# A change to a kernel

A Trainium2 kernel in Tile for eight cores. Each change is traced through the code before it is run; then its result is given, and at the end why.

## The inputs

From the reference program:

~~~python
kernel_name = 'mk_cond_resid_d2_seqx_r4_64bf8c'
~~~

The reference program's inputs, by name, type and shape, before any split over the cores:

~~~text
x: bfloat16 [16, 256, 512]
cond_2048: bfloat16 [16, 512]
L0_cond_W_emb: bfloat16 [512, 1024]
L0_cond_b_emb: bfloat16 [1024]
L0_cond_g_norm: bfloat16 [512]
L0_cond_W_qkv: bfloat16 [512, 1536]
L0_cond_g_q: bfloat16 [32]
L0_cond_g_k: bfloat16 [32]
L0_cond_W_out: bfloat16 [512, 512]
L1_cond_W_ih: bfloat16 [512, 1536]
L1_cond_W_hh: bfloat16 [512, 1536]
L1_cond_b_ih: bfloat16 [1536]
L1_cond_b_hh: bfloat16 [1536]
~~~

## The kernel

This version passes the check below.

~~~python
import concourse.bass as bass
import concourse.tile as tile
from concourse import mybir
AF = mybir.ActivationFunctionType
ALU = mybir.AluOpType
AX = mybir.AxisListType
BF = mybir.dt.bfloat16
F32 = mybir.dt.float32
ET = mybir.EngineType
T = 256
BLK = 64
BLOCKS = [(0, 32), (32, 32), (64, 64), (128, 64), (192, 64)]
OUTS = [(0, 64), (64, 64), (128, 64), (192, 48), (240, 16)]
PE_ORDER = [(1, 1), (1, 0), (1, 3), (0, 0), (0, 1), (3, 1), (0, 2), (2, 1), (3, 0), (3, 3), (2, 3), (2, 0), (0, 3), (3, 2), (1, 2), (2, 2)]
TWIN = (2, 3)
REP = 20
def input_shard_spec():
    b = ("core_a", "core_b", "hbm")
    return {"x": (b, None, None), "cond_2048": (b, None)}
def plan_scan(order, steps, tau=25.0):
    stream = [(t, k, m) for t in range(steps) for (k, m) in order]
    seen = []
    for k, m in order:
        if m not in seen:
            seen.append(m)
    loads = [(t, m) for t in range(steps) for m in seen]
    h_av = {(0, k): 0.0 for k in range(4)}
    free = {(t, m): 0.0 for m in range(4) for t in range(1 + (m in TWIN))}
    begun, count = set(), {}
    act_q, dve_q, plan = [(0.0, (0, 3, m), "cp", 0, m) for m in range(4)], [], []
    pe = act = dve = 0.0
    i = 0
    def soonest(q, at):
        return min((((max(x[0], at), x[1]), x) for x in q), default=None)
    while True:
        moved = False
        while i < len(stream):
            t, k, m = stream[i]
            if (t, k) not in h_av or ((t, m) not in begun and (t, m) not in free):
                break
            due = max(pe, h_av[(t, k)])
            for x in loads[:6]:
                if x == (t, m) or (x[0] <= t and x in free and max(pe, free[x]) + tau <= due + 3):
                    at = max(pe, free[x])
                    plan.append((at, "id", x[0], x[1], 0))
                    begun.add(x)
                    pe = at + tau
            loads = [x for x in loads[:8] if x not in begun] + loads[8:]
            at = max(pe, h_av[(t, k)])
            plan.append((at, "mm", t, m, k))
            pe = at + 3 * tau
            count[(t, m)] = count.get((t, m), 0) + 1
            if count[(t, m)] == 4:
                act_q.append((at + 2 * tau + 199, (t, 1, m), "sig", t, m))
            i += 1
            moved = True
        ca, cd = soonest(act_q, act), soonest(dve_q, dve)
        if ca is None and cd is None:
            if not moved:
                break
            continue
        if cd is None or (ca is not None and ca[0][0] <= cd[0][0]):
            at, x = ca[0][0], ca[1]
            act_q.remove(x)
            op, t, m = x[2:]
            plan.append((at, op, t, m, 0))
            act = at + DUR[op]
            if op == "sig":
                dve_q.append((at + 206, (t, 1, m), "s1", t, m))
            elif op == "tanh":
                dve_q.append((at + 206, (t, 0, m), "s2", t, m))
                free[(t + 1 + (m in TWIN), m)] = at + 216
        else:
            at, x = cd[0][0], cd[1]
            dve_q.remove(x)
            op, t, m = x[2:]
            plan.append((at, op, t, m, 0))
            dve = at + DUR[op]
            if op == "s1":
                act_q.append((at + 196, (t, 0, m), "tanh", t, m))
            else:
                h_av[(t + 1, m)] = at + 210
                if t + 1 < steps:
                    act_q.append((at + 200, (t + 1, 3, m), "cp", t + 1, m))
    return sorted(plan, key=lambda x: x[0])
DUR = {"id": 25.0, "mm": 75.0, "sig": 54, "tanh": 53, "cp": 95, "s1": 61, "s2": 61}
ENG = {"id": "PE", "mm": "PE", "sig": "ACT", "tanh": "ACT", "cp": "ACT", "s1": "DVE", "s2": "DVE"}
def fill_gaps(plan, chains):
    busy = {e: [] for e in ("PE", "ACT", "DVE")}
    for at, op, t, m, k in plan:
        busy[ENG[op]].append((at, at + DUR[op]))
    gaps = {}
    for e, iv in busy.items():
        g = [[b[0], c[0]] for b, c in zip([(0, iv[0][0])] + iv, iv) if False]
        for p, q in zip(iv, iv[1:]):
            if q[0] - p[1] > 20:
                g.append([p[1], q[0]])
        g.append([iv[-1][1], 1e12])
        gaps[e] = g
    ptr = {e: 0 for e in gaps}
    placed = []
    turn = 0
    for start, items in chains:
        end = []
        if items[0][0] == "PE":
            start = max(start, turn)
        for eng, dur, deps, emit in items:
            ready = max([start] + [end[i] + lat for i, lat in deps])
            if eng == "FREE":
                end.append(ready + dur)
                placed.append((ready, emit))
                continue
            i = ptr[eng]
            while True:
                lo, hi = gaps[eng][i]
                at = max(lo, ready)
                if at + dur <= hi:
                    break
                i += 1
            ptr[eng] = i
            gaps[eng][i][0] = at + dur
            placed.append((at, emit))
            end.append(at + dur)
        if items[0][0] == "PE":
            turn = max(end) + 250
    return placed
def kernel(tc, ins, outs):
    nc = tc.nc
    out = outs[0]
    V, S, P, G = nc.vector, nc.scalar, nc.tensor, nc.gpsimd
    def mm(o, l, r, start, stop, **kw):
        P.matmul(o, l, r, start=start, stop=stop, skip_group_check=True, **kw)
    with tc.sbuf_pool(name="keep", bufs=1) as kp:
        xt = kp.tile([128, 4, 512], BF, name="xt")
        nc.sync.dma_start(out=xt[:], in_=ins["x"].rearrange("b (h p) d -> p (b h) d", p=128))
        S.preload_act_table_set("natural_log_exp_and_others")
        ident = kp.tile([128, 128], BF, name="ident")
        rows = kp.tile([48, 128], BF, name="rows")
        G.memset(rows[:], 0.0)
        G.memset(ident[:], 0.0)
        G.affine_select(out=ident[:], in_=ident[:], compare_op=ALU.not_equal, fill=1.0, base=0,
                        pattern=[[-1, 128]], channel_multiplier=1)
        whh = kp.tile([128, 4, 12, 128], BF, name="whh")
        wih = kp.tile([128, 4, 12, 128], BF, name="wih")
        wout = kp.tile([128, 4, 512], BF, name="wout")
        x1 = kp.tile([128, 4, T, 2], BF, name="x1")
        gi = kp.tile([128, T, 4, 10], BF, name="gi")
        hist = kp.tile([128, T, 4, 6], BF, name="hist")
        h0 = kp.tile([128, 4, 2], BF, name="h0")
        vec = kp.tile([128, 48], F32, name="vec")
        bsum = kp.tile([128, 12], F32, name="bsum")
        oT = kp.tile([128, 4, 512], BF, name="oT")
        with tc.sbuf_pool(name="pro", bufs=1) as pr, tc.sbuf_pool(name="work", bufs=3) as wk, \
                tc.psum_pool(name="bkp", bufs=4) as bp, tc.psum_pool(name="scp", bufs=2) as sp:
            def bank(name, dt=F32, cols=512, rows=128):
                return bp.tile([rows, cols], dt, name=name, tag="bk")
            wemb = pr.tile([128, 4, 1024], BF, name="wemb")
            nc.scalar.dma_start(out=wemb[:], in_=ins["L0_cond_W_emb"].rearrange("(k p) c -> p k c", p=128))
            nc.sync.dma_start(out=rows[36:44, :], in_=ins["cond_2048"].rearrange("b (g p) -> (b g) p", p=128))
            nc.sync.dma_start(out=rows[24:32, :], in_=ins["L0_cond_b_emb"].rearrange("(g p) -> g p", p=128))
            nc.sync.dma_start(out=rows[32:36, :], in_=ins["L0_cond_g_norm"].rearrange("(g p) -> g p", p=128))
            nc.scalar.dma_start(out=rows[44:45, :].rearrange("a (r d) -> a r d", r=4),
                        in_=ins["L0_cond_g_q"].rearrange("(a r d) -> a r d", a=1, r=1).to_broadcast([1, 4, 32]))
            nc.scalar.dma_start(out=rows[45:46, :].rearrange("a (r d) -> a r d", r=4),
                        in_=ins["L0_cond_g_k"].rearrange("(a r d) -> a r d", a=1, r=1).to_broadcast([1, 4, 32]))
            nc.scalar.dma_start(out=rows[0:12, :], in_=ins["L1_cond_b_ih"].rearrange("(g p) -> g p", p=128))
            nc.scalar.dma_start(out=rows[12:24, :], in_=ins["L1_cond_b_hh"].rearrange("(g p) -> g p", p=128))
            wqkv = pr.tile([128, 4, 1536], BF, name="wqkv")
            for j in range(3):
                nc.sync.dma_start(out=wqkv[:, :, 512 * j:512 * j + 512],
                                  in_=ins["L0_cond_W_qkv"][:, 512 * j:512 * j + 512].rearrange("(k p) c -> p k c", p=128))
            nc.sync.dma_start(out=wout[:], in_=ins["L0_cond_W_out"].rearrange("(k p) c -> p k c", p=128))
            nc.sync.dma_start(out=wih[:], in_=ins["L1_cond_W_ih"].rearrange("(k p) (g c) -> p k g c", p=128, g=12))
            nc.sync.dma_start(out=whh[:], in_=ins["L1_cond_W_hh"].rearrange("(k p) (g c) -> p k g c", p=128, g=12))
            blk = pr.tile([128, 8, 32], BF, name="blk")
            G.memset(blk[:], 1.0 / 32)
            G.affine_select(out=blk[:], in_=blk[:], compare_op=ALU.is_ge, fill=0.0, base=0,
                            pattern=[[128, 8], [-32, 32]], channel_multiplier=1)
            G.affine_select(out=blk[:], in_=blk[:], compare_op=ALU.is_ge, fill=0.0, base=31,
                            pattern=[[-128, 8], [32, 32]], channel_multiplier=-1)
            spread = pr.tile([32, 8, 4, 32], BF, name="spread")
            G.memset(spread[:], 0.0)
            G.affine_select(out=spread[:], in_=spread[:], compare_op=ALU.not_equal, fill=1.0, base=0,
                            pattern=[[-4, 8], [-1, 4], [0, 32]], channel_multiplier=1)
            sel = pr.tile([128, 128], BF, name="sel")
            G.memset(sel[:], 0.0)
            for g in range(4):
                G.memset(sel[32 * g:32 * g + 1, :], 1.0)
            ones = pr.tile([128, 32], BF, name="ones")
            G.memset(ones[:], 1.0)
            mts = []
            for i in range(3):
                mt = pr.tile([128, 2, 128], BF, name=f"mt{i}")
                G.memset(mt[:], 0.0)
                mts.append(mt)
            tv = bank("tv", BF, 128)
            P.transpose(tv[:, 0:48], rows[:], ident[0:48, 0:48])
            V.tensor_copy(vec[:], tv[:, 0:48])
            condT = pr.tile([128, 4, 2], BF, name="condT")
            V.tensor_copy(condT[:], vec[:, 36:44].rearrange("p (b k) -> p k b", b=2))
            ss = pr.tile([128, 4], F32, name="ss")
            junk = pr.tile([128, 512], BF, name="junk")
            for i in range(4):
                S.activation(junk[:], xt[:, i, :], AF.Square, accum_out=ss[:, i:i + 1])
            rs = pr.tile([128, 4], F32, name="rs")
            V.tensor_scalar(rs[:], ss[:], 1.0 / 512, 1e-6, ALU.mult, ALU.add)
            S.activation(rs[:], rs[:], AF.Ln)
            S.activation(rs[:], rs[:], AF.Exp, scale=-0.5)
            xs = pr.tile([128, 4, 512], BF, name="xs")
            for i in range(4):
                V.tensor_scalar(xs[:, i, :], xt[:, i, :], rs[:, i:i + 1], None, ALU.mult)
            em = bank("em", F32, 16)
            for c in range(8):
                for k in range(4):
                    mm(em[:, 2 * c:2 * c + 2], wemb[:, k, 128 * c:128 * c + 128], condT[:, k, :], c == 0 and k == 0, k == 3)
            e1 = pr.tile([128, 8, 2], F32, name="e1")
            V.tensor_tensor(e1[:], em[:].rearrange("p (c b) -> p c b", b=2), vec[:, 24:32].unsqueeze(2).to_broadcast([128, 8, 2]), ALU.add)
            aa = pr.tile([128, 4, 2], F32, name="aa")
            V.scalar_tensor_tensor(aa[:], e1[:, 0:4, :], 1.0, vec[:, 32:36].unsqueeze(2).to_broadcast([128, 4, 2]), ALU.add, ALU.mult)
            xn = pr.tile([128, 4, 512], BF, name="xn")
            for k in range(4):
                xp = bank("xp", BF)
                for i in range(4):
                    P.transpose(xp[:, 128 * i:128 * i + 128], xs[:, i, 128 * k:128 * k + 128], ident[:])
                V.tensor_scalar(xn[:, k, 0:256], xp[:, 0:256], aa[:, k, 0:1], e1[:, 4 + k, 0:1], ALU.mult, ALU.add)
                S.activation(xn[:, k, 256:512], xp[:, 256:512], AF.Identity, bias=e1[:, 4 + k, 1:2], scale=aa[:, k, 1:2])
            gq = pr.tile([128, 2], F32, name="gq")
            V.tensor_scalar(gq[:, 0:1], vec[:, 44:45], 32.0 ** -0.5, None, ALU.mult)
            V.tensor_copy(gq[:, 1:2], vec[:, 45:46])
            V.tensor_copy(h0[:], condT[:])
            V.tensor_tensor(bsum[:, 0:8], vec[:, 0:8], vec[:, 12:20], ALU.add)
            V.tensor_scalar(bsum[:, 4:8], bsum[:, 4:8], -1.0, None, ALU.mult)
            V.tensor_copy(bsum[:, 8:12], vec[:, 8:12])
            G.memset(gi[:, :, :, 4:10:3], 0.0)
            for m in range(4):
                G.tensor_copy(gi[:, :, m, 5:9:3], vec[:, 20 + m:21 + m].unsqueeze(1).to_broadcast([128, T, 2]))
            for k in range(4):
                G.tensor_scalar(wih[:, k, 4:8, :], wih[:, k, 4:8, :], -1.0, None, ALU.mult)
            for k in range(4):
                G.tensor_scalar(whh[:, k, 4:8, :], whh[:, k, 4:8, :], -1.0, None, ALU.mult)
            qraw = pr.tile([128, 8, 512], BF, name="qraw")
            sq = pr.tile([128, 8, 512], BF, name="sq")
            qk = pr.tile([128, 8, 512], BF, name="qk")
            vt = pr.tile([128, 4, 512], BF, name="vt")
            def project(c):
                pq = bank("pq")
                for k in range(4):
                    mm(pq[:], wqkv[:, k, 128 * c:128 * c + 128], xn[:, k, :], k == 0, k == 3)
                V.tensor_copy(qraw[:, c, :], pq[:])
                S.activation(sq[:, c, :], pq[:], AF.Square)
            def values(i):
                pv = bank("pv")
                for k in range(4):
                    mm(pv[:], xn[:, k, 128 * i:128 * i + 128], wqkv[:, k, 1024:1536], k == 0, k == 3)
                S.activation(vt[:, i, :], pv[:], AF.Copy)
            def norms(cs):
                nrm = bank("nrm", F32, 512, 32)
                for n, c in enumerate(cs):
                    mm(nrm[:], blk[:, c, :], sq[:, c, :], n == 0, n == len(cs) - 1)
                rq = wk.tile([32, 512], F32, name="rq")
                rqb = wk.tile([32, 512], BF, name="rqb")
                V.tensor_scalar(rq[:], nrm[:], 1e-6, None, ALU.add)
                S.activation(rq[:], rq[:], AF.Ln)
                S.activation(rqb[:], rq[:], AF.Exp, scale=-0.5)
                return rqb
            def normed(c, rqb):
                pb = bank("pb")
                mm(pb[:], spread[:, c].rearrange("p a b -> p (a b)"), rqb[:], True, True)
                V.scalar_tensor_tensor(qk[:, c, :], qraw[:, c, :], gq[:, c // 4:c // 4 + 1], pb[:], ALU.mult, ALU.mult)
            def scores(u):
                b, c = u
                mt = mts[(4 * b + c) % 3]
                t0 = b * 256
                for pair in range(2):
                    sc = sp.tile([128, 2, 2, 256], F32, name="sc", tag="sc")
                    for j in range(2):
                        for gg in range(2):
                            g = 2 * pair + gg
                            r = slice(32 * g, 32 * g + 32)
                            mm(sc[:, gg, j, :], qk[r, c, t0 + 128 * j:t0 + 128 * j + 128], qk[r, 4 + c, t0:t0 + 256], True, True,
                               tile_position=(32 * g, 0))
                    V.tensor_reduce(mt[:, :, 64 * pair:64 * pair + 33:32], sc[:].rearrange("p g j k -> p j g k"), AX.X, ALU.max)
                return mt
            def attend(u, mt):
                b, c = u
                t0 = b * 256
                mtp = bank("mtp", BF, 256)
                for j in range(2):
                    P.transpose(mtp[:, 128 * j:128 * j + 128], mt[:, j, :], ident[:])
                nm = wk.tile([128, 256], BF, name="nm")
                S.activation(nm[:], mtp[:], AF.Copy, scale=-1.0)
                sts = [bank("st") for _ in range(4)]
                for kt in range(2):
                    for g in range(4):
                        r = slice(32 * g, 32 * g + 32)
                        mm(sts[g][:, 256 * kt:256 * kt + 256], qk[r, 4 + c, t0 + 128 * kt:t0 + 128 * kt + 128], qk[r, c, t0:t0 + 256],
                           kt == 0, False, tile_position=(32 * g, 0))
                    for g in range(4):
                        r = slice(32 * g, 32 * g + 32)
                        mm(sts[g][:, 256 * kt:256 * kt + 256], sel[r, :], nm[r, :], False, True, tile_position=(32 * g, 0))
                pes = []
                for g in range(4):
                    pe = wk.tile([128, 2, 256], BF, name="pe", tag=f"pe{g}")
                    S.activation(pe[:].rearrange("p a b -> p (a b)"), sts[g][:], AF.Exp)
                    pes.append(pe)
                return pes
            def combine(u, pes):
                b, c = u
                t0 = b * 256
                op = bank("op")
                for kt in range(2):
                    for g in range(4):
                        h = slice(128 * c + 32 * g, 128 * c + 32 * g + 32)
                        mm(op[32 * g:32 * g + 32, 0:256], vt[:, 2 * b + kt, h], pes[g][:, kt, :], kt == 0, False,
                           tile_position=(0, 32 * g))
                for kt in range(2):
                    for g in range(4):
                        mm(op[32 * g:32 * g + 32, 256:512], ones[:], pes[g][:, kt, :], False, kt == 1,
                           tile_position=(0, 32 * g))
                den = wk.tile([128, 256], F32, name="den")
                S.activation(den[:], op[:, 256:512], AF.Ln)
                S.activation(den[:], den[:], AF.Exp, scale=-1.0)
                V.tensor_tensor(oT[:, c, t0:t0 + 256], op[:, 0:256], den[:], ALU.mult)
            for c in (0, 4, 1, 5):
                project(c)
            ra = norms((0, 4, 1, 5))
            for c in (2, 6, 3, 7):
                project(c)
            for c in (0, 4, 1, 5):
                normed(c, ra)
            rz = norms((2, 6, 3, 7))
            units = [(0, 0), (1, 0), (0, 1), (1, 1), (0, 2), (1, 2), (0, 3), (1, 3)]
            mq = {}
            mq[0] = scores(units[0])
            for i in range(4):
                values(i)
            for c in (2, 6, 3, 7):
                normed(c, rz)
            pend = None
            for n, u in enumerate(units):
                if n + 1 < 8:
                    mq[n + 1] = scores(units[n + 1])
                pes = attend(u, mq[n])
                if pend:
                    combine(*pend)
                pend = (u, pes)
            combine(*pend)
        with tc.sbuf_pool(name="rec", bufs=1) as rp, tc.sbuf_pool(name="ow", bufs=2) as ow, \
                tc.psum_pool(name="rps", bufs=1) as rps, tc.psum_pool(name="tps", bufs=1) as tps, \
                tc.psum_pool(name="gps", bufs=1) as gps:
            warm = rp.tile([128, 1], F32, name="warm")
            rb = [rp.tile([128, 12], F32, name=f"rb{m}") for m in range(4)]
            dd = [rp.tile([128, 6], F32, name=f"dd{m}") for m in range(4)]
            ps = [[rps.tile([128, 512], F32, name=f"ps{m}_{i}") for i in range(1 + (m in TWIN))] for m in range(4)]
            def hcol(t, k):
                return h0[:, k, :] if t == 0 else hist[:, t - 1, k, 2::3]
            cnt = {}
            def emit(op, t, m, k):
                p, r = ps[m][t % len(ps[m])], rb[m]
                if op == "id":
                    mm(p[:, 0:10], ident[:], gi[:, t, m, :], True, False)
                elif op == "mm":
                    c = cnt[(t, m)] = cnt.get((t, m), 0) + 1
                    wide = p[:, 0:16 * REP].rearrange("p (r e) -> p r e", e=16)
                    for g, o in ((0, slice(0, 2)), (1, slice(2, 4)), (2, slice(5, 9, 3))):
                        if c == 4 and g == 2:
                            mm(p[:, o], whh[:, k, 4 * g + m, :], hcol(t, k), False, True)
                        else:
                            mm(wide[:, :, o], whh[:, k, 4 * g + m, :], hcol(t, k).unsqueeze(1).to_broadcast([128, REP, 2]), False, c == 4)
                elif op == "sig":
                    S.activation(r[:, 2:12:3], p[:, 0:4], AF.Sigmoid)
                elif op == "s1":
                    V.tensor_tensor_scan(p[:, 10:16], r[:, 0:6], p[:, 4:10], 0.0, ALU.mult, ALU.add)
                elif op == "cp":
                    S.activation(dd[m][:].rearrange("p (b e) -> p b e", b=2)[:, :, 0:3:2],
                                 hcol(t, m).unsqueeze(2).to_broadcast([128, 2, 2]), AF.Copy)
                elif op == "tanh":
                    S.activation(dd[m][:, 1:6:3], p[:, 12:16:3], AF.Tanh)
                else:
                    V.tensor_tensor_scan(hist[:, t, m, :], r[:, 6:12], dd[m][:], 0.0, ALU.mult, ALU.add)
            def gates_chain(t0, nt):
                items = []
                hold = {}
                half, off = t0 // 128, t0 % 128
                def add(eng, dur, deps, fn):
                    items.append((eng, dur, deps, fn))
                    return len(items) - 1
                def xmm(m, kind, i):
                    def fn():
                        if m == 0 and kind == "x" and i == 0:
                            hold["px"] = gps.tile([128, 4, 2, nt], F32, name="px", tag="gp")
                        px = hold["px"]
                        if kind == "x":
                            mm(px[:, m, i, :], xt[:, 2 * i + half, 128 * m:128 * m + 128], ident[:, off:off + nt], m == 0 and i == 0, False)
                        elif kind == "w":
                            mm(px[:, m], wout[:, i, 128 * m:128 * m + 128],
                               oT[:, i, :].rearrange("p (b t) -> p b t", b=2)[:, :, t0:t0 + nt], False, False)
                        else:
                            mm(px[:, m], ident[:], oT[:, m, :].rearrange("p (b t) -> p b t", b=2)[:, :, t0:t0 + nt], False, True)
                    return fn
                def xev(m):
                    def fn():
                        V.tensor_copy(x1[:, m, t0:t0 + nt, :].rearrange("p t b -> p b t"), hold["px"][:, m])
                    return fn
                def gmm(m, g, k):
                    def fn():
                        if g == 0 and k == 0:
                            hold[m] = gps.tile([128, 3, 2 * nt], F32, name="pg", tag="gp")
                        mm(hold[m][:, g], wih[:, k, 4 * g + m, :], x1[:, k, t0:t0 + nt].rearrange("p t b -> p (t b)"), g == 0 and k == 0, k == 3)
                    return fn
                def gev(m, g):
                    def fn():
                        o = gi[:, t0:t0 + nt, m, 2 * g:2 * g + 2] if g < 2 else gi[:, t0:t0 + nt, m, 6:10:3]
                        src = hold[m][:, g].rearrange("p (t b) -> p t b", b=2)
                        bias = bsum[:, 4 * g + m:4 * g + m + 1]
                        V.tensor_scalar(o, src, bias, None, ALU.add)
                    return fn
                wide = 2 * nt / 1.2
                last = None
                ev = []
                for m in range(4):
                    for i in range(2):
                        last = add("PE", max(wide / 2, 27), [], xmm(m, "x", i))
                    for i in range(4):
                        last = add("PE", max(wide, 27), [], xmm(m, "w", i))
                    last = add("PE", max(wide, 27), [], xmm(m, "o", 0))
                for m in range(4):
                    ev.append(add("DVE", 80 + 2 * nt / 0.96, [(last, 240)], xev(m)))
                done = []
                for m in range(4):
                    for g in range(3):
                        for k in range(4):
                            li = add("PE", max(wide, 27), [(ev[3], 250)] + [(d, 250) for ds in done for d in ds], gmm(m, g, k))
                    ds = []
                    for g in range(3):
                        ds.append(add("DVE", 80 + 2 * nt / 0.96, [(li, 240)], gev(m, g)))
                    done.append(ds)
                return items
            def out_chain(t0, nt):
                items = []
                hold = {}
                def adds(m):
                    def fn():
                        if m == 0:
                            hold["ot"] = ow.tile([128, 4, 2, nt], BF, name="ot", tag="ot")
                        G.tensor_tensor(hold["ot"][:, m], x1[:, m, t0:t0 + nt, :].rearrange("p t b -> p b t"),
                                        hist[:, t0:t0 + nt, m, 2::3].rearrange("p t b -> p b t"), ALU.add)
                    return fn
                def flip(m):
                    def fn():
                        if m == 0:
                            hold["tp"] = tps.tile([128, 512], BF, name="tp", tag="tp")
                        P.transpose(hold["tp"][0:2 * nt, 128 * m:128 * m + 128], hold["ot"][:, m].rearrange("p b t -> p (b t)"), ident[:])
                    return fn
                def evac(j):
                    def fn():
                        if j == 0:
                            hold["mine"] = ow.tile([128, 512], BF, name="mine", tag="mine")
                        V.tensor_copy(hold["mine"][0:2 * nt, 256 * j:256 * j + 256], hold["tp"][0:2 * nt, 256 * j:256 * j + 256])
                    return fn
                def send():
                    every = ow.tile([128, 8, 512], BF, name="every", tag="every")
                    mine = hold["mine"]
                    n = 2 * nt
                    with tc.collective(replica_groups=[list(range(8))], shared_outs=[every[:]], sems=1) as cc:
                        (recv,) = cc.sems
                        cc.remote_dma_broadcast_einops(every[0:n], mine[0:n], remote_sem=recv, repeat="R p f -> S p R f")
                        cc.wait_inc(recv, 16, acquire=[every[:]])
                    dst = out.rearrange("(r b) t d -> b t r d", b=2)
                    for b in range(2):
                        nc.sync.dma_start(out=dst[b, t0:t0 + nt], in_=every[nt * b:nt * b + nt])
                a = []
                for m in range(4):
                    items.append(("FREE", 300 + 4 * nt, [(m - 1, 0)] if m else [], adds(m)))
                for m in range(4):
                    items.append(("PE", 110, [(m, 100)], flip(m)))
                for j in range(2):
                    items.append(("DVE", 345, [(7, 240)], evac(j)))
                items.append(("FREE", 0, [(9, 200)], send))
                return items
            plan = plan_scan(PE_ORDER, T)
            when = {}
            for at, op, t, m, k in plan:
                if op == "s2":
                    when[t] = max(when.get(t, 0), at)
            chains = []
            for t0, nt in BLOCKS[1:]:
                chains.append((0 if t0 <= 64 else when[t0 - 128 + 2], gates_chain(t0, nt)))
            for t0, nt in OUTS:
                chains.append((when[t0 + nt - 1] + 300, out_chain(t0, nt)))
            chains.sort(key=lambda c: c[0])
            side = fill_gaps(plan, chains)
            todo = [(p[0], 0, n, ("op",) + tuple(p[1:])) for n, p in enumerate(plan)]
            todo += [(at, 1, n, fn) for n, (at, fn) in enumerate(side)]
            todo.sort(key=lambda x: x[:3])
            with tc.manual_schedule(engines={ET.PE, ET.Activation, ET.DVE}):
                S.activation(warm[:], oT[:, 3, 511:512], AF.Sigmoid)
                for m in range(4):
                    V.memset(rb[m][:], 0.0)
                    V.memset(rb[m][:, 7:12:3], -1.0)
                for _, _, _, fn in gates_chain(*BLOCKS[0]):
                    fn()
                for _, _, _, x in todo:
                    if isinstance(x, tuple):
                        emit(*x[1:])
                    else:
                        x()
~~~

## The check

Each version is built for the chip and then run in the instruction-level simulator with its race detector on. The run must end, and the outputs must be finite and agree with the reference within bounds. A version can fail by a data race, a semaphore race, a deadlock, NaN or inf, wrong values, a read of memory that it has not written, or a refusal by the build. The simulator fills memory that was never written with NaN and refuses most reads of bytes that still belong to an earlier tile. Tile gives a tile its slot at its first write; tiles of one tag take their slots in the order in which the code first writes them, while other ready work may be reordered; a deadlock over slots is found when the kernel is built.

## Change 1, to the kernel above

~~~diff
--- before.py
+++ after.py
@@ -9,49 +9,60 @@
 ET = mybir.EngineType
 T = 256
 BLK = 64
-BLOCKS = [(0, 32), (32, 32), (64, 64), (128, 64), (192, 64)]
+BLOCKS = [(t, 32) for t in range(0, 256, 32)]
 OUTS = [(0, 64), (64, 64), (128, 64), (192, 48), (240, 16)]
-PE_ORDER = [(1, 1), (1, 0), (1, 3), (0, 0), (0, 1), (3, 1), (0, 2), (2, 1), (3, 0), (3, 3), (2, 3), (2, 0), (0, 3), (3, 2), (1, 2), (2, 2)]
-TWIN = (2, 3)
-REP = 20
+PE_ORDER = [("z", 0, 0), ("n", 0, 0), ("r", 0, 0), ("r", 1, 0), ("r", 0, 1), ("n", 0, 1),
+            ("r", 1, 1), ("z", 0, 1), ("n", 1, 0), ("n", 1, 1), ("z", 1, 1), ("z", 1, 0)]
+REP = 16
+DUR = {"id": 25.0, "mm": 100.0, "r": 57, "z": 57, "tanh": 56, "cp": 104, "s1": 64, "s2": 68}
+ENG = {"id": "PE", "mm": "PE", "r": "ACT", "z": "ACT", "tanh": "ACT", "cp": "ACT", "s1": "DVE", "s2": "DVE"}
 def input_shard_spec():
     b = ("core_a", "core_b", "hbm")
     return {"x": (b, None, None), "cond_2048": (b, None)}
-def plan_scan(order, steps, tau=25.0):
-    stream = [(t, k, m) for t in range(steps) for (k, m) in order]
+def plan_scan(order, steps):
+    stream = [(t,) + b for t in range(steps) for b in order]
     seen = []
-    for k, m in order:
-        if m not in seen:
-            seen.append(m)
-    loads = [(t, m) for t in range(steps) for m in seen]
-    h_av = {(0, k): 0.0 for k in range(4)}
-    free = {(t, m): 0.0 for m in range(4) for t in range(1 + (m in TWIN))}
-    begun, count = set(), {}
-    act_q, dve_q, plan = [(0.0, (0, 3, m), "cp", 0, m) for m in range(4)], [], []
+    for g, G, K in order:
+        if (g, G) not in seen:
+            seen.append((g, G))
+    loads = [(t,) + b for t in range(steps) for b in seen]
+    h_av = {(0, 0): 0.0, (0, 1): 0.0}
+    free = {(0,) + b: 0.0 for b in seen}
+    begun, count, met = set(), {}, {}
+    act_q, dve_q, plan = [(0.0, 9, "cp", 0, G) for G in range(2)], [], []
     pe = act = dve = 0.0
     i = 0
     def soonest(q, at):
-        return min((((max(x[0], at), x[1]), x) for x in q), default=None)
+        return min((((max(x[0], at), x[3], x[1]), x) for x in q), default=None)
+    def meet(op, t, G, at, prio):
+        k = (op, t, G)
+        if k in met:
+            dve_q.append((max(at, met[k]), prio, op, t, G))
+        met[k] = at
     while True:
         moved = False
         while i < len(stream):
-            t, k, m = stream[i]
-            if (t, k) not in h_av or ((t, m) not in begun and (t, m) not in free):
+            t, g, G, K = stream[i]
+            x0 = (t, g, G)
+            if (t, K) not in h_av or (x0 not in begun and x0 not in free):
                 break
-            due = max(pe, h_av[(t, k)])
-            for x in loads[:6]:
-                if x == (t, m) or (x[0] <= t and x in free and max(pe, free[x]) + tau <= due + 3):
+            due = max(pe, h_av[(t, K)])
+            for x in loads[:8]:
+                if x == x0 or (x[0] <= t and x in free and max(pe, free[x]) + 25 <= due + 3):
                     at = max(pe, free[x])
-                    plan.append((at, "id", x[0], x[1], 0))
+                    plan.append((at, "id") + x + (0,))
                     begun.add(x)
-                    pe = at + tau
-            loads = [x for x in loads[:8] if x not in begun] + loads[8:]
-            at = max(pe, h_av[(t, k)])
-            plan.append((at, "mm", t, m, k))
-            pe = at + 3 * tau
-            count[(t, m)] = count.get((t, m), 0) + 1
-            if count[(t, m)] == 4:
-                act_q.append((at + 2 * tau + 199, (t, 1, m), "sig", t, m))
+                    pe = at + 25
+            loads = [x for x in loads[:12] if x not in begun] + loads[12:]
+            at = max(pe, h_av[(t, K)])
+            plan.append((at, "mm") + x0 + (K,))
+            pe = at + 100
+            count[x0] = count.get(x0, 0) + 1
+            if count[x0] == 2:
+                if g == "n":
+                    meet("s1", t, G, at + 75 + 215, 1)
+                else:
+                    act_q.append((at + 75 + 199, 1 if g == "r" else 2, g, t, G))
             i += 1
             moved = True
         ca, cd = soonest(act_q, act), soonest(dve_q, dve)
@@ -62,32 +73,34 @@
         if cd is None or (ca is not None and ca[0][0] <= cd[0][0]):
             at, x = ca[0][0], ca[1]
             act_q.remove(x)
-            op, t, m = x[2:]
-            plan.append((at, op, t, m, 0))
+            op, t, G = x[2:]
+            plan.append((at, op, t, "", G, 0))
             act = at + DUR[op]
-            if op == "sig":
-                dve_q.append((at + 206, (t, 1, m), "s1", t, m))
+            if op == "r":
+                meet("s1", t, G, at + 210, 1)
+                free[(t + 1, "r", G)] = at + 220
+            elif op == "z":
+                meet("s2", t, G, at + 210, 0)
+                free[(t + 1, "z", G)] = at + 220
             elif op == "tanh":
-                dve_q.append((at + 206, (t, 0, m), "s2", t, m))
-                free[(t + 1 + (m in TWIN), m)] = at + 216
+                meet("s2", t, G, at + 210, 0)
+                free[(t + 1, "n", G)] = at + 220
         else:
             at, x = cd[0][0], cd[1]
             dve_q.remove(x)
-            op, t, m = x[2:]
-            plan.append((at, op, t, m, 0))
+            op, t, G = x[2:]
+            plan.append((at, op, t, "", G, 0))
             dve = at + DUR[op]
             if op == "s1":
-                act_q.append((at + 196, (t, 0, m), "tanh", t, m))
+                act_q.append((at + 204, 0, "tanh", t, G))
             else:
-                h_av[(t + 1, m)] = at + 210
+                h_av[(t + 1, G)] = at + 217
                 if t + 1 < steps:
-                    act_q.append((at + 200, (t + 1, 3, m), "cp", t + 1, m))
+                    act_q.append((at + 205, 9, "cp", t + 1, G))
     return sorted(plan, key=lambda x: x[0])
-DUR = {"id": 25.0, "mm": 75.0, "sig": 54, "tanh": 53, "cp": 95, "s1": 61, "s2": 61}
-ENG = {"id": "PE", "mm": "PE", "sig": "ACT", "tanh": "ACT", "cp": "ACT", "s1": "DVE", "s2": "DVE"}
 def fill_gaps(plan, chains):
     busy = {e: [] for e in ("PE", "ACT", "DVE")}
-    for at, op, t, m, k in plan:
+    for at, op, t, g, G, K in plan:
         busy[ENG[op]].append((at, at + DUR[op]))
     gaps = {}
     for e, iv in busy.items():
@@ -114,7 +127,7 @@
             while True:
                 lo, hi = gaps[eng][i]
                 at = max(lo, ready)
-                if at + dur <= hi:
+                if at + dur <= hi + (8 if eng == "PE" else 0):
                     break
                 i += 1
             ptr[eng] = i
@@ -127,7 +140,7 @@
 def kernel(tc, ins, outs):
     nc = tc.nc
     out = outs[0]
-    V, S, P, G = nc.vector, nc.scalar, nc.tensor, nc.gpsimd
+    V, S, P, Q = nc.vector, nc.scalar, nc.tensor, nc.gpsimd
     def mm(o, l, r, start, stop, **kw):
         P.matmul(o, l, r, start=start, stop=stop, skip_group_check=True, **kw)
     with tc.sbuf_pool(name="keep", bufs=1) as kp:
@@ -136,16 +149,16 @@
         S.preload_act_table_set("natural_log_exp_and_others")
         ident = kp.tile([128, 128], BF, name="ident")
         rows = kp.tile([48, 128], BF, name="rows")
-        G.memset(rows[:], 0.0)
-        G.memset(ident[:], 0.0)
-        G.affine_select(out=ident[:], in_=ident[:], compare_op=ALU.not_equal, fill=1.0, base=0,
+        Q.memset(rows[:], 0.0)
+        Q.memset(ident[:], 0.0)
+        Q.affine_select(out=ident[:], in_=ident[:], compare_op=ALU.not_equal, fill=1.0, base=0,
                         pattern=[[-1, 128]], channel_multiplier=1)
         whh = kp.tile([128, 4, 12, 128], BF, name="whh")
         wih = kp.tile([128, 4, 12, 128], BF, name="wih")
         wout = kp.tile([128, 4, 512], BF, name="wout")
         x1 = kp.tile([128, 4, T, 2], BF, name="x1")
-        gi = kp.tile([128, T, 4, 10], BF, name="gi")
-        hist = kp.tile([128, T, 4, 6], BF, name="hist")
+        gi = kp.tile([128, T, 32], BF, name="gi")
+        hist = kp.tile([128, T, 24], BF, name="hist")
         h0 = kp.tile([128, 4, 2], BF, name="h0")
         vec = kp.tile([128, 48], F32, name="vec")
         bsum = kp.tile([128, 12], F32, name="bsum")
@@ -173,25 +186,25 @@
             nc.sync.dma_start(out=wih[:], in_=ins["L1_cond_W_ih"].rearrange("(k p) (g c) -> p k g c", p=128, g=12))
             nc.sync.dma_start(out=whh[:], in_=ins["L1_cond_W_hh"].rearrange("(k p) (g c) -> p k g c", p=128, g=12))
             blk = pr.tile([128, 8, 32], BF, name="blk")
-            G.memset(blk[:], 1.0 / 32)
-            G.affine_select(out=blk[:], in_=blk[:], compare_op=ALU.is_ge, fill=0.0, base=0,
+            Q.memset(blk[:], 1.0 / 32)
+            Q.affine_select(out=blk[:], in_=blk[:], compare_op=ALU.is_ge, fill=0.0, base=0,
                             pattern=[[128, 8], [-32, 32]], channel_multiplier=1)
-            G.affine_select(out=blk[:], in_=blk[:], compare_op=ALU.is_ge, fill=0.0, base=31,
+            Q.affine_select(out=blk[:], in_=blk[:], compare_op=ALU.is_ge, fill=0.0, base=31,
                             pattern=[[-128, 8], [32, 32]], channel_multiplier=-1)
             spread = pr.tile([32, 8, 4, 32], BF, name="spread")
-            G.memset(spread[:], 0.0)
-            G.affine_select(out=spread[:], in_=spread[:], compare_op=ALU.not_equal, fill=1.0, base=0,
+            Q.memset(spread[:], 0.0)
+            Q.affine_select(out=spread[:], in_=spread[:], compare_op=ALU.not_equal, fill=1.0, base=0,
                             pattern=[[-4, 8], [-1, 4], [0, 32]], channel_multiplier=1)
             sel = pr.tile([128, 128], BF, name="sel")
-            G.memset(sel[:], 0.0)
+            Q.memset(sel[:], 0.0)
             for g in range(4):
-                G.memset(sel[32 * g:32 * g + 1, :], 1.0)
+                Q.memset(sel[32 * g:32 * g + 1, :], 1.0)
             ones = pr.tile([128, 32], BF, name="ones")
-            G.memset(ones[:], 1.0)
+            Q.memset(ones[:], 1.0)
             mts = []
             for i in range(3):
                 mt = pr.tile([128, 2, 128], BF, name=f"mt{i}")
-                G.memset(mt[:], 0.0)
+                Q.memset(mt[:], 0.0)
                 mts.append(mt)
             tv = bank("tv", BF, 128)
             P.transpose(tv[:, 0:48], rows[:], ident[0:48, 0:48])
@@ -231,13 +244,12 @@
             V.tensor_tensor(bsum[:, 0:8], vec[:, 0:8], vec[:, 12:20], ALU.add)
             V.tensor_scalar(bsum[:, 4:8], bsum[:, 4:8], -1.0, None, ALU.mult)
             V.tensor_copy(bsum[:, 8:12], vec[:, 8:12])
-            G.memset(gi[:, :, :, 4:10:3], 0.0)
             for m in range(4):
-                G.tensor_copy(gi[:, :, m, 5:9:3], vec[:, 20 + m:21 + m].unsqueeze(1).to_broadcast([128, T, 2]))
+                Q.tensor_copy(gi[:, :, 16 + 4 * m:20 + 4 * m:2], vec[:, 20 + m:21 + m].unsqueeze(1).to_broadcast([128, T, 2]))
             for k in range(4):
-                G.tensor_scalar(wih[:, k, 4:8, :], wih[:, k, 4:8, :], -1.0, None, ALU.mult)
+                Q.tensor_scalar(wih[:, k, 4:8, :], wih[:, k, 4:8, :], -1.0, None, ALU.mult)
             for k in range(4):
-                G.tensor_scalar(whh[:, k, 4:8, :], whh[:, k, 4:8, :], -1.0, None, ALU.mult)
+                Q.tensor_scalar(whh[:, k, 4:8, :], whh[:, k, 4:8, :], -1.0, None, ALU.mult)
             qraw = pr.tile([128, 8, 512], BF, name="qraw")
             sq = pr.tile([128, 8, 512], BF, name="sq")
             qk = pr.tile([128, 8, 512], BF, name="qk")
@@ -349,35 +361,46 @@
                 tc.psum_pool(name="rps", bufs=1) as rps, tc.psum_pool(name="tps", bufs=1) as tps, \
                 tc.psum_pool(name="gps", bufs=1) as gps:
             warm = rp.tile([128, 1], F32, name="warm")
-            rb = [rp.tile([128, 12], F32, name=f"rb{m}") for m in range(4)]
-            dd = [rp.tile([128, 6], F32, name=f"dd{m}") for m in range(4)]
-            ps = [[rps.tile([128, 512], F32, name=f"ps{m}_{i}") for i in range(1 + (m in TWIN))] for m in range(4)]
+            ra = [rp.tile([128, 8], F32, name=f"ra{G}") for G in range(2)]
+            rz = [rp.tile([128, 12], F32, name=f"rz{G}") for G in range(2)]
+            dd = [rp.tile([128, 12], F32, name=f"dd{G}") for G in range(2)]
+            ps = {(g, G): rps.tile([128, 512], F32, name=f"ps{g}{G}") for g in "rzn" for G in range(2)}
+            slot = {("r", 0): (0, 4), ("r", 1): (4, 4), ("z", 0): (8, 4), ("z", 1): (12, 4), ("n", 0): (16, 8), ("n", 1): (24, 8)}
             def hcol(t, k):
-                return h0[:, k, :] if t == 0 else hist[:, t - 1, k, 2::3]
-            cnt = {}
-            def emit(op, t, m, k):
-                p, r = ps[m][t % len(ps[m])], rb[m]
+                return h0[:, k, :] if t == 0 else hist[:, t - 1, 6 * k + 2:6 * k + 6:3]
+            seen = set()
+            def emit(op, t, g, G, K):
                 if op == "id":
-                    mm(p[:, 0:10], ident[:], gi[:, t, m, :], True, False)
+                    o, n = slot[(g, G)]
+                    mm(ps[(g, G)][:, 0:n], ident[:], gi[:, t, o:o + n], True, False)
                 elif op == "mm":
-                    c = cnt[(t, m)] = cnt.get((t, m), 0) + 1
+                    last = (t, g, G) in seen
+                    seen.add((t, g, G))
+                    p = ps[(g, G)]
                     wide = p[:, 0:16 * REP].rearrange("p (r e) -> p r e", e=16)
-                    for g, o in ((0, slice(0, 2)), (1, slice(2, 4)), (2, slice(5, 9, 3))):
-                        if c == 4 and g == 2:
-                            mm(p[:, o], whh[:, k, 4 * g + m, :], hcol(t, k), False, True)
-                        else:
-                            mm(wide[:, :, o], whh[:, k, 4 * g + m, :], hcol(t, k).unsqueeze(1).to_broadcast([128, REP, 2]), False, c == 4)
-                elif op == "sig":
-                    S.activation(r[:, 2:12:3], p[:, 0:4], AF.Sigmoid)
+                    for k in (2 * K, 2 * K + 1):
+                        for j in range(2):
+                            w = whh[:, k, 4 * "rzn".index(g) + 2 * G + j, :]
+                            o = slice(4 * j, 4 * j + 4, 2) if g == "n" else slice(2 * j, 2 * j + 2)
+                            if last and k % 2 and j:
+                                mm(p[:, o], w, hcol(t, k), False, True)
+                            else:
+                                mm(wide[:, :, o], w, hcol(t, k).unsqueeze(1).to_broadcast([128, REP, 2]), False, last and k % 2 == 1)
+                elif op == "r":
+                    S.activation(ra[G][:, 1:8:2], ps[("r", G)][:, 0:4], AF.Sigmoid)
+                elif op == "z":
+                    S.activation(rz[G][:, 2:12:3], ps[("z", G)][:, 0:4], AF.Sigmoid)
                 elif op == "s1":
-                    V.tensor_tensor_scan(p[:, 10:16], r[:, 0:6], p[:, 4:10], 0.0, ALU.mult, ALU.add)
+                    p = ps[("n", G)]
+                    V.tensor_tensor_scan(p[:, 8:16], ra[G][:], p[:, 0:8], 0.0, ALU.mult, ALU.add)
                 elif op == "cp":
-                    S.activation(dd[m][:].rearrange("p (b e) -> p b e", b=2)[:, :, 0:3:2],
-                                 hcol(t, m).unsqueeze(2).to_broadcast([128, 2, 2]), AF.Copy)
+                    h = h0[:].rearrange("p k b -> p (k b)")[:, 4 * G:4 * G + 4] if t == 0 else hist[:, t - 1, 12 * G + 2:12 * G + 12:3]
+                    S.activation(dd[G][:].rearrange("p (j e) -> p j e", e=3)[:, :, 0:3:2],
+                                 h.unsqueeze(2).to_broadcast([128, 4, 2]), AF.Copy)
                 elif op == "tanh":
-                    S.activation(dd[m][:, 1:6:3], p[:, 12:16:3], AF.Tanh)
+                    S.activation(dd[G][:, 1:12:3], ps[("n", G)][:, 9:16:2], AF.Tanh)
                 else:
-                    V.tensor_tensor_scan(hist[:, t, m, :], r[:, 6:12], dd[m][:], 0.0, ALU.mult, ALU.add)
+                    V.tensor_tensor_scan(hist[:, t, 12 * G:12 * G + 12], rz[G][:], dd[G][:], 0.0, ALU.mult, ALU.add)
             def gates_chain(t0, nt):
                 items = []
                 hold = {}
@@ -410,12 +433,12 @@
                     return fn
                 def gev(m, g):
                     def fn():
-                        o = gi[:, t0:t0 + nt, m, 2 * g:2 * g + 2] if g < 2 else gi[:, t0:t0 + nt, m, 6:10:3]
+                        o = gi[:, t0:t0 + nt, 8 * g + 2 * m:8 * g + 2 * m + 2] if g < 2 else gi[:, t0:t0 + nt, 17 + 4 * m:20 + 4 * m:2]
                         src = hold[m][:, g].rearrange("p (t b) -> p t b", b=2)
                         bias = bsum[:, 4 * g + m:4 * g + m + 1]
                         V.tensor_scalar(o, src, bias, None, ALU.add)
                     return fn
-                wide = 2 * nt / 1.2
+                wide = 2 * nt / 1.95 + 2
                 last = None
                 ev = []
                 for m in range(4):
@@ -443,8 +466,8 @@
                     def fn():
                         if m == 0:
                             hold["ot"] = ow.tile([128, 4, 2, nt], BF, name="ot", tag="ot")
-                        G.tensor_tensor(hold["ot"][:, m], x1[:, m, t0:t0 + nt, :].rearrange("p t b -> p b t"),
-                                        hist[:, t0:t0 + nt, m, 2::3].rearrange("p t b -> p b t"), ALU.add)
+                        Q.tensor_tensor(hold["ot"][:, m], x1[:, m, t0:t0 + nt, :].rearrange("p t b -> p b t"),
+                                        hist[:, t0:t0 + nt, 6 * m + 2:6 * m + 6:3].rearrange("p t b -> p b t"), ALU.add)
                     return fn
                 def flip(m):
                     def fn():
@@ -473,19 +496,19 @@
                 for m in range(4):
                     items.append(("FREE", 300 + 4 * nt, [(m - 1, 0)] if m else [], adds(m)))
                 for m in range(4):
-                    items.append(("PE", 110, [(m, 100)], flip(m)))
+                    items.append(("PE", 68, [(m, 100)], flip(m)))
                 for j in range(2):
                     items.append(("DVE", 345, [(7, 240)], evac(j)))
                 items.append(("FREE", 0, [(9, 200)], send))
                 return items
             plan = plan_scan(PE_ORDER, T)
             when = {}
-            for at, op, t, m, k in plan:
+            for at, op, t, g, G, K in plan:
                 if op == "s2":
                     when[t] = max(when.get(t, 0), at)
             chains = []
             for t0, nt in BLOCKS[1:]:
-                chains.append((0 if t0 <= 64 else when[t0 - 128 + 2], gates_chain(t0, nt)))
+                chains.append((t0, gates_chain(t0, nt)))
             for t0, nt in OUTS:
                 chains.append((when[t0 + nt - 1] + 300, out_chain(t0, nt)))
             chains.sort(key=lambda c: c[0])
@@ -495,9 +518,10 @@
             todo.sort(key=lambda x: x[:3])
             with tc.manual_schedule(engines={ET.PE, ET.Activation, ET.DVE}):
                 S.activation(warm[:], oT[:, 3, 511:512], AF.Sigmoid)
-                for m in range(4):
-                    V.memset(rb[m][:], 0.0)
-                    V.memset(rb[m][:, 7:12:3], -1.0)
+                for i in range(2):
+                    V.memset(ra[i][:], 0.0)
+                    V.memset(rz[i][:], 0.0)
+                    V.memset(rz[i][:, 1:12:3], -1.0)
                 for _, _, _, fn in gates_chain(*BLOCKS[0]):
                     fn()
                 for _, _, _, x in todo:
~~~

### Trace

1. Hunks in order.
- `BLOCKS` becomes eight blocks of 32; `PE_ORDER` becomes 12 triples (gate, output half G, input half K); `TWIN` goes; `REP` is 16.
- `plan_scan` is rewritten for ops id, mm, r, z, tanh, cp, s1, s2; `meet` joins two producers.
- `fill_gaps` unpacks six fields and lets a PE item overrun a gap by 8.
- `nc.gpsimd` is renamed from `G` to `Q`.
- `gi` becomes `[128, T, 32]`, `hist` `[128, T, 24]`; a `gi` memset is removed and the b_hh copy is re-indexed.
- `ra`, `rz`, `dd` and six `ps` banks replace `rb`, `dd`, `ps`; `emit` and `hcol` are rewritten.
- `gev`, `adds`, durations, chain starts and initial memsets change.

2. Names. Is a gpsimd use of `G` left? `G` is now an integer local to `kernel` (`for at, op, t, g, G, K in plan`), so an earlier `G.memset` would be unbound. The uses are rows, ident, blk, spread, sel, ones, mts, the gi copy, wih, whh and adds; each became `Q.`. `ra` and `rz` were results of `norms`, but their last readers (`normed(c, ra)`, `normed(c, rz)`) come before the rebinding. Plan tuples are `(at, op, t, g, G, K)`, and `emit(*x[1:])` passes five arguments to a five-argument function. Closed.

3. Space. `ps` has six one-bank tiles; `tps` and `gps` have one each: 8 of 8, as before (4 + 2 twins + 2). `px` is 4*2*32*4 = 1024 bytes and `pg` 3*64*4 = 768, both inside a bank. `gi` shrinks from 20480 to 16384 bytes per partition; `hist` stays 12288.

4. Is every `gi` byte written? Gate r writes `2*m..2*m+1` (0..7), z writes 8..15, n writes 17+4m and 19+4m; `Q.tensor_copy` writes 16+4m and 18+4m. All 32 are covered, so the removed memset leaves no hole. `slot` reads r at 0/4, z at 8/12 and n at 16/24, matching m = 2G+j.

5. s1 arithmetic. `id` fills p[0:8] as (b_hh, gi_n) pairs. The n matmuls hit `slice(4*j, 4*j+4, 2)`, the even columns. `ra` has zeros at even places and r at `1:8:2`. The scan gives hn, then r*hn + gi_n; tanh reads `9:16:2`, exactly those four in the order 2j+b. The p operand is the single PSUM input, as VectorE requires, and the fp32 output to PSUM is a 4-byte type.

6. s2 arithmetic. `rz` is (0, -1, 1-z) four times, since z weights and bias are negated. `dd` is (h, n, h). The scan gives h, n-h, h+(1-z)(n-h): the GRU update. State sits at 12G+3(2j+b)+2. `hcol` for k=3 reads 20 and 23; for G=1, j=1 the writes are 12+6+2 = 20 and 23. `cp` reads 14,17,20,23 for G=1; at t=0 `h0` flattened gives 4G..4G+3. `adds` uses the same index.

7. PSUM bits. `id` has start=True, which by the Trainium skill's PSUM page clears the whole bank's bits. `wide` covers 256 columns; replicas first overwrite, then accumulate. Do they touch s1's output 8:16? Residues modulo 16 are 0..7 only. Each (g, G) occurs twice in `PE_ORDER`, K=0 and K=1 once each, so all four k are added; `last` is true on the second.

8. Planner, step 0. PE: id z0 at 0, z00 25, n00 150, r00 275, r10 400, r01 500, n01 600, r11 700, z01 800, n10 925, n11 1025, z11 1150, z10 1250, end 1350. r0 runs at 774; s1(0) at 984; tanh0 1188; s2(0) 1398; h(1,0) available 1615. s1(1) 1315, tanh1 1519, z1 1575, s2(1) 1785, h(1,1) 2002. The next step's K=0 matmuls run 1615..2015, so r01 is not delayed. The period is 1515.

9. Does emission order keep every write before its read? The n bank's next id waits for tanh+220; r and z banks wait for their own sigmoid. r(t+1) needs h(t+1), hence s2(t), hence s1(t), so `ra` is free. z(t+1) likewise follows s2(t). One gap: `meet` for s2 does not include cp. cp(1,0) becomes ready at 1398+205 = 1603 and ACT is free after z1 at 1632; s2(1,0) comes near 2913. cp(1,1), ready at 1990, also precedes its s2. Each step repeats this, so it closes.

10. Do the gate chains finish ahead of their ids, now that starts are `t0` nanoseconds? PE gaps per step: 1375..1408 (33) and 1483..1615 (132). With the 8 slack, items of 64/1.95+2 = 34.8 fit 1 + 4 per step. A block has 28 projection items (about 6 steps) and four groups of 12 (5+5+2, three steps each). The DVE gap after s2(1) is about 646 and takes four evacuations of 147, so each dependency clears before the next step's PE gap. About 18 steps per block: block 1 is done near step 18, before 32; block 7 near 126, before 224. No id reads `gi` early.

11. `gp` slots, bufs=1. `gmm` waits for ev[3]+250 and all earlier `done`; chains are serialised by `turn`. Each new tile's first write is therefore emitted after its predecessor's last read.

12. Out chains are now placed after all gates because starts sort first. The first flips fall near step 127, and chain 2 is ready near 129. Can `tp` (bufs=1) lock PE? In the crowded case chain 1 flips take two steps, two of 68 per 132 gap. The first evacuation of 345 runs after s2(1) of the second of those steps; 345 more does not fit in 646, so the second goes one step later, after s2(1). Chain 2's first flip sits in that step's PE gap, before that evacuation in emission order. PE would wait for the slot.

13. Does that wait close a cycle? DVE ops before the evacuation in that step are s1(0), s1(1), s2(0) and s2(1). Their matmuls end with z10, which PE issues before the gap holding the flip. DVE can reach the evacuation, release `tp`, and PE goes on: a stall, no cycle. `ot` has two slots; GpSimd waiting for one holds nothing that earlier flips need.

14. Adds are emitted 300 after the last s2 of their rows and after the x1 evacuations. The overrun of 8 changes only time keys; PE order stays by start.

15. Weighing. Layouts, bits and planner order hold. The riskiest new access is `gi[:, t, o:o + n]` read by `id` for a block filled in narrow gaps; step 10's margin closes it. Next is the `tp` slot order, closed by the matmuls preceding the flip. A pass is the expectation.

Verdict before the run: it passes the check (chance of passing: 87 in 100).

### Result

The version passed the check.

## Why change 1 passed

A near version read memory that it had not written, or went out of bounds:

~~~text
concourse.bass_interp.WorkerFailure: Worker process crashed during simulation: 1 (exit code 1), 2 (exit code 1), 3 (exit code 1), 4 (exit code 1), 5 (exit code 1), 6 (exit code 1), 7 (exit code 1), 8 (exit code 1)
Worker 1 raised RuntimeError: Attempt to read data for sbuf tensor gi_111 (id: 13) accessed memory that's partially uninitialized
(The other workers' errors are in this exception's `raised`, and on stderr.)
~~~

From that version to this one:

~~~diff
--- before.py
+++ after.py
@@ -10,5 +10,5 @@
 T = 256
 BLK = 64
-BLOCKS = [(0, 32), (32, 32), (64, 64), (128, 64), (192, 64)]
+BLOCKS = [(t, 32) for t in range(0, 256, 32)]
 OUTS = [(0, 64), (64, 64), (128, 64), (192, 48), (240, 16)]
 PE_ORDER = [("z", 0, 0), ("n", 0, 0), ("r", 0, 0), ("r", 1, 0), ("r", 0, 1), ("n", 0, 1),
@@ -128,5 +128,5 @@
                 lo, hi = gaps[eng][i]
                 at = max(lo, ready)
-                if at + dur <= hi:
+                if at + dur <= hi + (8 if eng == "PE" else 0):
                     break
                 i += 1
@@ -439,5 +439,5 @@
                         V.tensor_scalar(o, src, bias, None, ALU.add)
                     return fn
-                wide = 2 * nt / 1.2
+                wide = 2 * nt / 1.95 + 2
                 last = None
                 ev = []
@@ -497,5 +497,5 @@
                     items.append(("FREE", 300 + 4 * nt, [(m - 1, 0)] if m else [], adds(m)))
                 for m in range(4):
-                    items.append(("PE", 110, [(m, 100)], flip(m)))
+                    items.append(("PE", 68, [(m, 100)], flip(m)))
                 for j in range(2):
                     items.append(("DVE", 345, [(7, 240)], evac(j)))
@@ -509,5 +509,5 @@
             chains = []
             for t0, nt in BLOCKS[1:]:
-                chains.append((0 if t0 <= 64 else when[t0 - 128 + 2], gates_chain(t0, nt)))
+                chains.append((t0, gates_chain(t0, nt)))
             for t0, nt in OUTS:
                 chains.append((when[t0 + nt - 1] + 300, out_chain(t0, nt)))
~~~

`todo.sort` orders emission by planned time, and for `BLOCKS[1:]` the code forces no block's `gev` writes ahead of the `id` that reads `gi[:, t, o:o + n]`. Only enough PE gap time keeps the write first.

The planned step leaves PE gaps of 33 and 132. In the near version a 32-row item costs 64/1.2 = 53.3 (each of the eight x items `max(wide / 2, 27)` = 27), with no overrun allowed: two of 53.3 fit in the 132 gap, none in the 33. Block (32, 32) then needs 12 steps for its projection and 6 for each of four 12-item groups. Its last group ends no earlier than the gap after step 35. The first four `id` ops for t = 32, that of r for G = 1 among them, are emitted in the gap after step 31, before group m = 3 is evacuated. That matches the message: `gi_111` "partially uninitialized". The exact `id` is likely one for G = 1, since the message names none. The next block, 64 rows at 106.7 an item, would also have been late (not run).

Here `wide = 2 * nt / 1.95 + 2` gives 34.8 and `hi + (8 if eng == "PE" else 0)` admits it to the 33 gap and four to the 132 gap. A 32-row block takes about 18 steps, so block 1 ends near step 18. The read rule is the message's; the schedule is the code's.

On a chip. No chip run of this version is shown, and a pass in the simulator leaves that open.

The trace in hindsight. The forecast was right. Step 10 decided it: five items per step, 6 steps of projection plus four groups of three, 18 in all. Recounting gives the same: 28 projection items fill six steps, and four items of 34.8 total 139.3 against 132 + 8. Step 8's times recount exactly, period 1515 included. Step 10 leaves out that the eight x items of a block cost 27, not 34.8; five items a step still holds, so its counts stand. 

The pass settles the doubt in steps 12 and 13 about the `tp` slot: no deadlock was found. Whether the crowded case there occurs was not counted from the plan; it was taken as a worst case. No step rested on left-out lines.

To carry over. When emission order comes from planned times, count how many items fit each gap and check that each block's last write is emitted before its first reader, especially where durations, block sizes or slack change.
